# A change to a kernel

A Trainium2 kernel in raw Bass. Each change is traced through the code before it is run; then its result is given, and at the end why.

## The inputs

From the reference program:

~~~python
kernel_name = 'mk_metaformer_d1_conv_nhwc768_r2_e43b19'
~~~

The reference program's inputs, by name, type and shape:

~~~text
x: float32 [4, 32, 32, 384]
L0_conv_in_proj_w: float32 [384, 384]
L0_conv_conv_w: float32 [192, 1, 3, 3]
L0_conv_conv_b: float32 [192]
L0_conv_x_proj_w: float32 [4, 56, 192]
L0_conv_dt_projs_w: float32 [4, 192, 24]
L0_conv_dt_projs_b: float32 [4, 192]
L0_conv_A_logs: float32 [768, 16]
L0_conv_Ds: float32 [768]
L0_conv_out_norm_g: float32 [192]
L0_conv_out_norm_b: float32 [192]
L0_conv_out_proj_w: float32 [384, 192]
L0_ffn_Wg: float32 [8, 384]
L0_ffn_bg: float32 [8]
L0_ffn_W1: float32 [8, 469, 384]
L0_ffn_W2: float32 [8, 469, 384]
L0_ffn_W3: float32 [8, 384, 469]
~~~

## The kernel

This version passes the check below. Parts that the changes do not touch are left out, as marked.

~~~python
from contextlib import ExitStack
import concourse.bass as bass
from concourse import mybir
F32 = mybir.dt.float32
BF16 = mybir.dt.bfloat16
I32 = mybir.dt.int32
U32 = mybir.dt.uint32
ALU = mybir.AluOpType
ACT = mybir.ActivationFunctionType
AX_X = mybir.AxisListType.X
P = 128
NB, HH, WW, DM = 4, 32, 32, 384
L = HH * WW
DI, NS, R, ND = 192, 16, 24, 4
PAIRS = NB // 2
CG = 3
KC = DM // P
TT = L // P
HALF = 512
NE, F = 8, 469
# ... lines 21 to 26 left out
KORDER = (0, 2, 1, 3)
PREP = (2, 3, 0, 1)
ROW = DM + 3
MEAN, RSTD, NUM = DM, DM + 1, DM + 2
MAX_LOG = 80.5
F_LAST = F - (FC - 1) * P
def build(nc, x, w_in, conv_w, conv_b, w_xd, w_dt, bias_row, a_log, d_skip, ln_g, ln_b, w_out,
          w_gate, b_gate, w1, w2, w3, sel, ident_d, half_ones, tri_d, out):
    ctx = ExitStack()
    with ctx:
# ... lines 37 to 40 left out
        def sems(*ns):
            return [sem(n) for n in ns]
# ... lines 43 to 46 left out
        ident = sb("ident", [P, P])
# ... lines 48 to 51 left out
        one = sb("one", [P, 1])
        small = sb("small", [P, 16, 6])
        mv = sb("mv", [P, 16, 2])
        rstd = sb("rstd", [P, 16])
        gate = sb("gate", [P, TILES, NE])
        wg = sb("wg", [P, KC, NE])
# ... lines 58 to 60 left out
        ARENA = 51700
        arena = sb("arena", [P, ARENA])
# ... lines 63 to 68 left out
        GL = CG * L
        g3 = lambda ap: ap.rearrange("p (j l) -> p j l", j=CG)
        X = [carve(GL) for _ in range(U)]
        dA = [carve(GL) for _ in range(2)]
        delta, du = [None] * 2, [None] * 2
# ... lines 74 to 76 left out
        post_at = top[0]
# ... lines 78 to 86 left out
        wout = carve(CG * DM).rearrange("p (j m) -> p j m", j=CG)
# ... lines 88 to 90 left out
        dsk = carve(ND * CG).rearrange("p (k j) -> p k j", k=ND)
# ... lines 92 to 94 left out
        X3, dA3, delta3, du3 = ([g3(t) for t in ts_] for ts_ in (X, dA, delta, du))
        xc3, y3 = g3(xc), g3(y)
        xin = [X[b].rearrange("p (t c) -> p t c", t=TT) for b in range(2)]
        xnT = [dA[b].rearrange("p (k l) -> p k l", k=KC) for b in range(2)]
        padf = arena[:, 2 * GL:2 * GL + CG * PW * PW]
        pad = padf.rearrange("p (j h w) -> p j h w", j=CG, h=PW)
        acc3 = delta3[0]
        win = du[0][:, 0:KC * DM].rearrange("p (k m) -> p k m", k=KC)
        zs = arena[:, 10 * GL:11 * GL]
        zs3 = g3(zs)
# ... lines 105 to 110 stand in the diff
                 for i in range(2)]
        wxd = y[:, 0:CG * ND * P].rearrange("p (k j m) -> p k j m", k=ND, j=CG)
# ... lines 113 to 119 stand in the diff
        z2 = xc
        tn = [arena[:, xc_at + i * DM:xc_at + (i + 1) * DM] for i in range(4)]
        tnT = [arena[:, xc_at + (4 + i) * DM:xc_at + (5 + i) * DM].rearrange("p (k m) -> p k m", k=KC)
               for i in range(2)]
        top[0] = 0
        W1 = carve(KC * NE * F).rearrange("p (k n) -> p k n", k=KC)
        W2 = carve(KC * NE * F).rearrange("p (k n) -> p k n", k=KC)
        W3 = carve(FC * NE * DM).rearrange("p (k n) -> p k n", k=FC)
        assert top[0] <= post_at
        top[0] = trow0_at
        trow0f = carve(2 * TT * ROW)
        trow0 = trow0f.rearrange("p (t c) -> p t c", t=2 * TT)
        top[0] = max(top[0], late_at)
        iota_n = carve(NT)
        rev = carve(NE)
        hot = carve(TILES * NE).rearrange("p (t e) -> p t e", t=TILES)
# ... lines 136 to 140 left out
        base = carve(NE)
# ... lines 142 to 146 left out
        xn = [carve(DM) for _ in range(2)]
        xsT = [carve(KC * P).rearrange("p (k m) -> p k m", k=KC) for _ in range(2)]
        act1 = [carve(F) for _ in range(2)]
        hid = [carve(F) for _ in range(2)]
        hidT = [carve(FC * P).rearrange("p (k m) -> p k m", k=FC) for _ in range(2)]
        yo = [carve(DM) for _ in range(2)]
        pad_row = sb("pad_row", [P, ROW])
        gap = sb("gap", [P, 4])
        psum = ctx.enter_context(nc.psum_tensor("psum", [P, 8, HALF], F32))
        bank = [psum[:, i, :] for i in range(8)]
        Y3 = psum[:, 0:6, :].rearrange("p (j h) n -> p j (h n)", j=CG)
        V3 = [psum[:, 2 + 2 * j:4 + 2 * j, :].rearrange("p h n -> p (h n)") for j in range(CG)]
        s_const, s_consts2, s_padrow, s_setup, s_vset, s_alog = sems(
            "const_loaded", "late_const_loaded", "pad_row_ready", "setup_done", "dve_setup", "a_log_clamped")
        s_x = sems("x_loaded_0", "x_loaded_1")
# ... lines 162 to 170 stand in the diff
        s_bcps, s_bc, s_dA, s_dbu, s_scan, s_hc, s_xfree = sems(
            "bc_in_psum", "bc_ready", "dA_ready", "dbu_ready", "scan_done", "hc_ready", "x_slot_free")
        s_yrow, s_skip, s_ysum, s_mean, s_yc, s_sq, s_var2, s_std2, s_yn, s_yg, s_zld, s_yz = sems(
            "y_row_taken", "skip_added", "y_summed", "mean_in_psum", "yc_ready", "sq_ready", "var_in_psum",
            "std2_ready", "yn_ready", "yg_ready", "z_loaded", "yz_ready")
        s_xr = sems("x_again_0", "x_again_1")
        s_ops, s_t, s_tv, s_ts, s_cols, s_num, s_tn, s_tTps, s_tT, s_gps, s_gate, s_tst = sems(
            "out_in_psum", "t_ready", "t_var_ready", "t_std_ready", "row_columns", "row_numbers", "tn_ready",
            "tnT_in_psum", "tnT_ready", "gate_in_psum", "gate_ready", "t_stored")
        s_vch, s_ach, s_gch = sems("dve_chain", "act_chain", "pool_chain")
        s_wl, s_t0, s_hot, s_cum, s_slot, s_scat, s_zf = sems(
# ... lines 182 to 184 left out
        s_yst = sems("y_tile_stored_0", "y_tile_stored_1")
        s_gap, s_xnn, s_eTps, s_eT, s_h, s_sil, s_hid, s_hTps, s_hT, s_yps, s_yo = sems(
            "gap_written", "tile_normed", "xsT_in_psum", "xsT_ready", "hidden_in_psum", "silu_ready", "hidden_ready",
# ... lines 188 to 193 stand in the diff
        @block.sync
        def _(sp):
            def load_x(p):
# ... lines 197 to 200 left out
            sp.dma_start(ident[:, :], ident_d).then_inc(s_const, 16)
            sp.dma_start(xin[1], x[1].rearrange("(t q) c -> q t c", q=P)).then_inc(s_x[1], 16)
            sp.dma_start(win, w_in).then_inc(s_win, 16)
            for dst, src in ((mean_w[:, :], half_ones), (tri[:, :], tri_d), (selw[0:96], sel), (A, a_log),
                             (cw, conv_w), (cb, conv_b), (brow, bias_row), (dsk, d_skip), (lng, ln_g),
                             (lnb, ln_b), (wout, w_out), (wg[:, :, :], w_gate),
                             (bg[:, :], b_gate.partition_broadcast(P))):
                sp.dma_start(dst, src).then_inc(s_const, 16)
            for p in range(PAIRS):
                if p:
                    sp.wait_ge(s_ops, 16 * p)
                sp.dma_start(wxd, w_xd).then_inc(s_wprep, 16)
                sp.dma_start(wdt[0:64], w_dt).then_inc(s_wprep, 16)
                sp.wait_ge(s_z, 6 * (p + 1))
                if p:
                    sp.wait_ge(s_zld, 16 * p)
                    sp.wait_ge(s_tst, 16)
                sp.dma_start(z_dram, zs).then_inc(s_zst, 16)
                def store_steps(i):
                    sp.wait_ge(s_du, ND * p + i + 1)
                    sp.dma_start(step_dram[i, 0], delta[i]).then_inc(s_stepst[i], 16)
                    sp.dma_start(step_dram[i, 1], du[i]).then_inc(s_stepst[i], 16)
                for i, kk in enumerate(PREP):
                    sp.wait_ge(s_split, ND * p + i + 1)
                    for r, part in enumerate(parts[i % 2]):
# ... lines 226 to 229 left out
                for i in range(2):
                    sp.wait_ge(s_scan, (ND * p + i + 1) * SN + C_SCAN)
                    sp.wait_ge(s_stepst[i], 32 * (p + 1))
                    sp.dma_start(delta[i], step_dram[i, 0]).then_inc(s_steps[i], 16)
# ... lines 234 to 253 stand in the diff
            sp.dma_start(trow0f, t_dram).then_inc(s_t0, 16)
            for k in range(KC):
                sp.dma_start(W2[:, k, :], w2[k]).then_inc(s_wl, 16)
# ... lines 257 to 259 left out
            def load_rows(n, slot_):
                sp.dma_start(xs[slot_], sorted_in[bass.ds(n * P, P), :]).then_inc(s_xs[slot_], 16)
# ... lines 262 to 268 left out
        def _(g):
            g.memset(pad_row[:, 0:NUM], 0.0).then_inc(s_gch, 1)
            g.iota(pad_row[:, NUM:NUM + 1].bitcast(I32), [[0, 1]], base=TOK, channel_multiplier=0).then_inc(s_gch, 1)
# ... lines 272 to 278 left out
                g.dma_start(sorted_in[n * P:(n + 1) * P, :], pad_row[:, :]).then_inc(s_zf, 16)
            for p in range(PAIRS):
                if p:
# ... lines 282 to 287 stand in the diff
                    c = ND * p + kk
                    with g.Fori(0, NS // U) as i:
                        for u in range(U):
                            n = i * U + u
                            g.wait_ge(s_bc, n * 4 + (c * 4 * NS + 4 + C_BC))
                            for j in range(CG):
# ... lines 294 to 302 stand in the diff
                    g.tensor_tensor(y3[:, j, :], y3[:, j, :], g3(z2)[:, j, :], ALU.mult).then_inc(s_yz, 1)
            g.iota(iota_n, [[1, NT]], base=0, channel_multiplier=0, allow_small_or_imprecise_dtypes=True)\
             .then_inc(s_gch, 1)
            g.iota(rev, [[-1, NE]], base=NE, channel_multiplier=0, allow_small_or_imprecise_dtypes=True)\
# ... lines 307 to 313 stand in the diff
            g.wait_ge(s_t0, 16)
            for t in range(2 * TT):
                g.indirect_dma_start(sorted_in, bass.IndirectOffsetOnAxis(slot_u[:, t:t + 1], 0),
                                     trow0[:, t, :], None).then_inc(s_scat, 16)
            def store_rows(n, slot_):
                g.wait_ge(s_gap, n + 1)
                g.wait_ge(s_yo, n + 1)
                g.tensor_tensor(gap[:, slot_:slot_ + 1], one[:, :], one[:, :], ALU.mult).then_inc(s_gap, 1)
                g.indirect_dma_start(out, bass.IndirectOffsetOnAxis(xs[slot_][:, NUM:NUM + 1].bitcast(U32), 0),
# ... lines 323 to 330 left out
        def _(a):
            count = [0]
            def own(ins):
                count[0] += 1
                ins.then_inc(s_ach, 1)
                a.wait_ge(s_ach, count[0])
            a.sem_inc(s_bc, C_BC)
            for p in range(PAIRS):
                a.wait_ge(s_var, p + 1)
                a.activation(rstd[:, :], rstd[:, :], ACT.Sqrt).then_inc(s_std, 1)
# ... lines 341 to 347 left out
                for q in range(6):
                    a.wait_ge(s_proj, p * 12 + 6 + q + 1)
                    j, h = q // 2, q % 2
                    a.activation(zs3[:, j, h * HALF:(h + 1) * HALF], bank[2 + q], ACT.Silu).then_inc(s_z, 1)
                if p:
                    a.wait_ge(s_gps, 16 * p)
                for j in range(CG):
                    a.wait_ge(s_conv, p * CG + j + 1)
                    a.activation(xcT3[:, j, :].rearrange("p (w h) -> p w h", w=WW),
                                 acc3[:, j, :].rearrange("p (h w) -> p w h", w=WW), ACT.Silu).then_inc(s_xc, 1)
                for j in range(CG):
                    a.activation(xc3[:, j, :], acc3[:, j, :], ACT.Silu).then_inc(s_xc, 1)
                a.preload_act_table_set("natural_log_exp_and_others")
                if p == 0:
                    a.wait_ge(s_alog, 1)
# ... lines 363 to 371 stand in the diff
                        a.wait_ge(s_stack[par], 96 * (2 * p + 1))
                    for h in range(2):
                        cs = slice(h * HALF, (h + 1) * HALF)
# ... lines 375 to 393 stand in the diff
                    a.wait_ge(s_hc, n * CG + (c * SN + CG - U * CG + C_HC))
                    for h in range(2):
                        for q, dst in enumerate((Bs[u], Cs[u])):
                            a.wait_ge(s_bcps, n * 4 + (c * 4 * NS + 2 * h + q + 1))
                            a.activation(dst[:, h * HALF:(h + 1) * HALF], bank[6 + q], ACT.Copy).then_inc(s_bc, 1)
                def exps(kk, n, u):
                    c = ND * p + kk
                    for j in range(CG):
                        a.wait_ge(s_scan, n * CG + (c * SN + j + 1 - 2 * CG + C_SCAN))
                        a.activation(dA3[u % 2][:, j, :], delta3[steps_of(kk)][:, j, :], ACT.Exp,
                                     scale=A[:, KORDER[kk], j, n:n + 1] if isinstance(n, int)
                                     else A[:, KORDER[kk], j, bass.ds(n, 1)]).then_inc(s_dA, 1)
                a.wait_ge(s_zst, 16 * (p + 1))
                a.wait_ge(s_du, ND * (p + 1))
                a.wait_ge(s_stack[0], 192 * (p + 1))
                a.wait_ge(s_stack[1], 192 * (p + 1))
                copies(0, 0, 0)
                for kk in range(ND):
                    if kk >= 2:
# ... lines 413 to 419 stand in the diff
                        copies(kk, u + 1, (u + 1) % U)
                    with a.Fori(1, NS // U - 1) as i:
                        for u in range(U):
                            exps(kk, i * U + u, u)
                            copies(kk, i * U + u + 1, (u + 1) % U)
                    for u in range(U):
                        n = NS - U + u
                        exps(kk, n, u)
                        if n + 1 < NS:
                            copies(kk, n + 1, (u + 1) % U)
                        elif kk + 1 < ND:
                            copies(kk + 1, 0, 0)
                for h in range(2):
                    cs = slice(h * HALF, (h + 1) * HALF)
                    a.wait_ge(s_yc, 2 * p + h + 1)
                    a.activation(sq3[:, :, cs], y3[:, :, cs], ACT.Square).then_inc(s_sq, 1)
                for h in range(2):
                    a.wait_ge(s_var2, 2 * p + h + 1)
                    a.activation(std[:, h * HALF:(h + 1) * HALF], bank[2 + h], ACT.Sqrt, bias=eps5[:, :])\
                     .then_inc(s_std2, 1)
                for j in range(CG):
# ... lines 441 to 462 stand in the diff
            a.preload_act_table(ACT.Silu)
            with a.Fori(0, NT // 2 - 1) as i:
                for u in range(2):
# ... lines 466 to 471 left out
        def _(v):
            count = [0]
            def own(ins):
                count[0] += 1
                ins.then_inc(s_vch, 1)
                v.wait_ge(s_vch, count[0])
            v.memset(eps5[:, :], 1e-5)
            v.memset(one[:, :], 1.0).then_inc(s_vset, 1)
            v.sem_inc(s_dbu, C_DBU)
            v.sem_inc(s_scan, C_SCAN)
            v.sem_inc(s_xfree, C_X)
            for p in range(PAIRS):
# ... lines 484 to 491 left out
                v.tensor_scalar(rstd[:, :], mv[:, :, 1], 1e-6, None, ALU.add).then_inc(s_var, 1)
                v.wait_ge(s_std, p + 1)
                own(v.reciprocal(rstd[:, :], rstd[:, :]))
                for b in range(2):
                    for t in range(TT):
                        q = b * TT + t
                        v.tensor_scalar(xin[b][:, t, :], xin[b][:, t, :], mv[:, q, 0:1], rstd[:, q:q + 1],
                                        ALU.subtract, ALU.mult).then_inc(s_xn, 1)
# ... lines 500 to 505 left out
                for q in range(6):
                    j, h = q // 2, q % 2
                    v.wait_ge(s_proj, p * 12 + q + 1)
                    v.tensor_copy(pad[:, j, 1 + 16 * h:17 + 16 * h, 1:1 + WW],
                                  bank[2 + q].rearrange("p (h w) -> p h w", w=WW)).then_inc(s_xh, 1)
                v.wait_ge(s_xh, p * 6 + 6)
                for t in range(9):
                    dy, dx = t // 3, t % 3
                    for j in range(CG):
                        src = pad[:, j, dy:dy + HH, dx:dx + WW]
                        dst = acc3[:, j, :].rearrange("p (h w) -> p h w", w=WW)
                        if t == 0:
                            ins = v.tensor_scalar(dst, src, cw[:, j, 0:1], cb[:, j:j + 1], ALU.mult, ALU.add)
                        else:
                            ins = v.scalar_tensor_tensor(dst, src, cw[:, j, t:t + 1], dst, ALU.mult, ALU.add)
                        if t == 8:
                            ins.then_inc(s_conv, 1)
# ... lines 523 to 549 stand in the diff
                    c = ND * p + kk
                    if kk < 2:
                        v.wait_ge(s_du, ND * (p + 1))
                    else:
                        v.wait_ge(s_steps[kk - 2], 32 * (p + 1))
                    step = -1 if KORDER[kk] >= 2 else 1
                    with v.Fori(0, NS // U) as i:
                        for u in range(U):
                            n = i * U + u
                            v.wait_ge(s_bc, n * 4 + (c * 4 * NS + 3 + C_BC))
                            v.wait_ge(s_xfree, n + (c * NS + 1 - U + C_X))
                            v.tensor_tensor(X3[u], du3[steps_of(kk)], Bs[u][:, None, :].to_broadcast([P, CG, L]),
                                            ALU.mult).then_inc(s_dbu, 1)
                            v.wait_ge(s_dbu, n + (c * NS + 1 + C_DBU))
# ... lines 564 to 569 left out
                for j in range(CG):
                    ins = v.scalar_tensor_tensor(y3[:, j, :], xc3[:, j, :], dsk[:, 0, j:j + 1], y3[:, j, :],
# ... lines 572 to 574 left out
                v.wait_ge(s_xfree, ND * NS * (p + 1) + C_X)
                for j in range(CG):
                    v.tensor_tensor(y3[:, j, :].rearrange("p (h w) -> p h w", w=WW),
                                    Y3[:, j, :].rearrange("p (w h) -> p h w", w=WW),
                                    y3[:, j, :].rearrange("p (h w) -> p h w", w=WW), ALU.add).then_inc(s_ysum, 1)
                for h in range(2):
                    cs = slice(h * HALF, (h + 1) * HALF)
                    v.wait_ge(s_mean, 2 * p + 2)
                    v.tensor_tensor(y3[:, :, cs], y3[:, :, cs],
                                    bank[h][:, None, :].to_broadcast([P, CG, HALF]), ALU.subtract)\
                     .then_inc(s_yc, 1)
                v.wait_ge(s_std2, 2 * p + 2)
                own(v.reciprocal(std, std))
# ... lines 588 to 618 stand in the diff
                                bg[:, None, :].to_broadcast([P, 2 * TT, NE]), ALU.add).then_inc(s_gate, 1)
            v.wait_ge(s_gate, PAIRS)
            v.wait_ge(s_gch, 4)
            E3 = [P, TILES, NE]
            bc = lambda ap: ap[:, None, :].to_broadcast(E3)
            own(v.tensor_reduce(best, gate[:, :, :], AX_X, ALU.max))
            own(v.tensor_tensor(hot, gate[:, :, :], best[:, :, None].to_broadcast(E3), ALU.is_equal))
            own(v.tensor_tensor(hot, hot, bc(rev), ALU.mult))
            own(v.tensor_reduce(best, hot, AX_X, ALU.max))
            v.tensor_tensor(hot, bc(rev), best[:, :, None].to_broadcast(E3), ALU.is_equal).then_inc(s_hot, 1)
            v.wait_ge(s_cum, 2)
            inside = bank[3][:, 0:TILES * NE].rearrange("p (t e) -> p t e", e=NE)
            totals = bank[4][:, 0:TILES * NE].rearrange("p (t e) -> p t e", e=NE)
            for e in range(NE):
                ins = v.tensor_tensor_scan(pre[:, :, e], ones[:, 0:TILES], totals[:, :, e], 0.0, ALU.mult, ALU.add)
# ... lines 634 to 644 left out
            own(v.tensor_tensor(pre, pre, hot, ALU.mult))
            own(v.tensor_reduce(slot, pre, AX_X, ALU.add))
            v.tensor_copy(slot_u[:, :], slot).then_inc(s_slot, 1)
            own(v.tensor_tensor(cmp, iota_n[:, :, None].to_broadcast([P, NT, NE]),
                                ends[:, None, :].to_broadcast([P, NT, NE]), ALU.is_ge))
            own(v.tensor_reduce(ef, cmp, AX_X, ALU.add))
            own(v.tensor_scalar(ef, ef, float(NE - 1), None, ALU.min))
            v.tensor_copy(expert_i[:, :], ef).then_inc(s_slot, 1)
            v.wait_ge(s_scat, 16 * TILES)
            def norm(n, k, f):
                v.wait_ge(s_xs[k], f * 16 + 16)
                if not (isinstance(n, int) and n < 2):
                    v.wait_ge(s_eTps, n - 1)
                v.tensor_scalar(xn[k % 2], xs[k][:, 0:DM], xs[k][:, MEAN:MEAN + 1], xs[k][:, RSTD:RSTD + 1],
                                ALU.subtract, ALU.mult).then_inc(s_xnn, 1)
# ... lines 660 to 665 stand in the diff
                v.wait_ge(s_hTps, n + 1)
                v.tensor_copy(hidT[u][:, 0:FC - 1, :],
                              bank[5][:, 0:(FC - 1) * P].rearrange("p (k m) -> p k m", k=FC - 1)).then_inc(s_hT, 1)
                v.tensor_copy(hidT[u][0:F_LAST, FC - 1, :], bank[5][0:F_LAST, (FC - 1) * P:FC * P])\
                 .then_inc(s_hT, 1)
            def y_out(n, k, stored):
                u = k % 2
                v.wait_ge(s_yps, n + 1)
                if stored is not None:
                    v.wait_ge(s_yst[u], stored * 16)
                v.tensor_tensor(yo[u], bank[6 + u][:, 0:DM], xs[k][:, 0:DM], ALU.add).then_inc(s_yo, 1)
# ... lines 677 to 697 left out
        def _(pe):
# ... lines 699 to 701 left out
            for p in range(PAIRS):
                if p:
                    pe.wait_ge(s_tT, 16 * p)
                for b in range(2):
                    for k in range(KC):
                        for h in range(2):
                            q = (b * KC + k) * 2 + h
                            pe.wait_ge(s_xn, p * 16 + b * TT + 4 * h + 4)
                            if q >= 2:
                                pe.wait_ge(s_xT, p * 12 + q - 1)
                            for t in range(4):
                                ins = pe.transpose(bank[q % 2][:, t * P:(t + 1) * P],
                                                   xin[b][:, h * 4 + t, k * P:(k + 1) * P], ident[:, :])
# ... lines 715 to 719 left out
                for g in range(12):
# ... lines 721 to 723 left out
                    for b in range(2):
                        for k in range(KC):
                            ins = pe.matmul(bank[2 + g % 6][64 * b:64 * b + 64, :],
                                            win[:, k, j * 64:(j + 1) * 64],
# ... lines 728 to 753 stand in the diff
                    c = ND * p + kk
                    for h in range(2):
                        for q, st in enumerate((stackB[kk], stackC[kk])):
                            pe.wait_ge(s_bc, n * 4 + (c * 4 * NS + 2 * h + q - 1 + C_BC))
                            lhs = selw[0:96, n, :] if isinstance(n, int) else \
                                selw[0:96, bass.ds(n, 1), :].rearrange("k o m -> k (o m)")
                            pe.matmul(bank[6 + q], lhs, st[0:96, h * HALF:(h + 1) * HALF],
                                      start=True, stop=True).then_inc(s_bcps, 1)
                def sums(kk, n, u, last=False):
                    c = ND * p + kk
                    for j in range(CG):
                        pe.wait_ge(s_hc, n * CG + (c * SN + j + 1 + C_HC))
                        for h in range(2):
                            ins = pe.matmul(Y3[:, j, h * HALF:(h + 1) * HALF], ident[:, :],
                                            X3[u][:, j, h * HALF:(h + 1) * HALF], start=False, stop=last,
                                            skip_group_check=True)
                    ins.then_inc(s_xfree, 1)
# ... lines 771 to 776 left out
                pe.wait_ge(s_vread, CG * ND * (p + 1))
                pe.wait_ge(s_hi, 2 * ND * (p + 1))
# ... lines 779 to 781 left out
                spread(0, 0)
                spread(0, 1)
                for kk in range(ND):
# ... lines 785 to 787 left out
                    with pe.Fori(0, NS // U - 1) as i:
                        for u in range(U):
                            spread(kk, i * U + u + 2)
                            sums(kk, i * U + u, u)
                    for u in range(U):
# ... lines 793 to 803 stand in the diff
                        ins = pe.matmul(bank[h], mean_w[:, :], y3[:, j, h * HALF:(h + 1) * HALF],
                                        start=(j == 0), stop=(j == CG - 1))
                    ins.then_inc(s_mean, 1)
                for h in range(2):
                    pe.wait_ge(s_sq, 2 * p + h + 1)
                    for j in range(CG):
# ... lines 810 to 840 stand in the diff
            pe.matmul(bank[4][:, 0:TILES * NE], ones[:, :], hotf, start=True, stop=True).then_inc(s_cum, 1)
            pe.wait_ge(s_slot, 2)
            pe.wait_ge(s_scat, 16 * TILES)
            pe.wait_ge(s_wl, 16 * (2 * KC + FC))
            expert_reg = [pe.alloc_register("expert_even"), pe.alloc_register("expert_odd")]
            def fetch_expert(n, u):
                at = expert_i[0:1, n:n + 1] if isinstance(n, int) else expert_i[0:1, bass.ds(n, 1)]
                pe.reg_load(expert_reg[u], at)
            def expert(u):
                return pe.snap(expert_reg[u], min_val=0, max_val=NE - 1)
            def rows_T(n, u):
                pe.wait_ge(s_xnn, n + 1)
                if not (isinstance(n, int) and n == 0):
                    pe.wait_ge(s_eT, n)
# ... lines 855 to 868 stand in the diff
                if not (isinstance(n, int) and n == 0):
                    pe.wait_ge(s_hT, n * 2)
                for k in range(FC):
                    m = P if k < FC - 1 else F_LAST
                    ins = pe.transpose(bank[5][0:m, k * P:(k + 1) * P], hid[u][:, k * P:k * P + m], ident[:, :])
                ins.then_inc(s_hTps, 1)
            def down(n, u, e):
                pe.wait_ge(s_hT, n * 2 + 2)
                if not (isinstance(n, int) and n < 2):
                    pe.wait_ge(s_yo, n - 1)
                for k in range(FC):
                    m = P if k < FC - 1 else F_LAST
                    ins = pe.matmul(bank[6 + u][:, 0:DM], hidT[u][0:m, k, :], W3[0:m, k, bass.ds(e * DM, DM)],
                                    start=(k == 0), stop=(k == FC - 1))
# ... lines 883 to 899 stand in the diff
            with pe.Fori(0, (NT - 4) // 2) as i:
                tile_step(i * 2 + 3, 1)
                tile_step(i * 2 + 4, 0)
            tile_step(NT - 1, 1, more=False)
            hidden_T(NT - 1, 1)
            down(NT - 1, 1, expert(1))
def kernel(**inputs):
# ... lines 907 to 920 left out
    for k in range(ND):
        for j in range(CG):
            for b in range(2):
                rows = slice(64 * b, 64 * b + 64)
# ... lines 925 to 969 left out
~~~

## The check

Each version is built for the chip and then run in the instruction-level simulator with its race detector on. The run must end, and the outputs must be finite and agree with the reference within bounds. A version can fail by a data race, a semaphore race, a deadlock, NaN or inf, wrong values, a read of memory that it has not written, or a refusal by the build. The simulator fills memory that was never written with NaN and refuses most reads of bytes that still belong to an earlier tile.

## Change 1, to the kernel above

~~~diff
--- before.py
+++ after.py
@@ -105,6 +105,7 @@
         xcT, xcT3 = X[0], X3[0]
         E = [X[1], X[2]]
         one_e = X[3]
+        ln_e = arena[:, post_at:post_at + GL]
         xd = [dA[0][:, 0:L], dA[0][:, L:2 * L]]
         res = dA[0][:, 2 * L:3 * L]
         parts = [[dA[1][:, (3 * i + r) * (L // 2):(3 * i + r + 1) * (L // 2)].bitcast(BF16) for r in range(3)]
@@ -113,7 +114,8 @@
         wdt = y[:, CG * ND * P:2 * CG * ND * P].rearrange("p (k j m) -> p k j m", k=ND, j=CG)
         top[0] = post_at
         trow = carve(2 * TT * ROW).rearrange("p (t c) -> p t c", t=2 * TT)
-        sq = trow.rearrange("p t c -> p (t c)")[:, TT * ROW:TT * ROW + GL]
+        row_of = trow.rearrange("p (t b) c -> p t b c", b=2)
+        sq = du[1]
         sq3 = g3(sq)
         std = carve(L)
         trow0_at = top[0]
@@ -162,9 +164,9 @@
         s_var, s_std, s_xn, s_xTps, s_xT, s_win, s_proj, s_xh, s_z, s_zst, s_pad, s_conv, s_xc = sems(
             "var_ready", "std_ready", "xn_ready", "xT_in_psum", "xT_ready", "win_loaded", "proj_in_psum",
             "xh_ready", "z_ready", "z_stored", "pad_cleared", "conv_done", "xc_ready")
-        s_wprep, s_xdps, s_xd, s_hi, s_split, s_vps, s_e, s_ln, s_u, s_vread, s_delta, s_du = sems(
-            "prep_weights", "xd_in_psum", "xd_ready", "hi_ready", "split_ready", "dt_in_psum", "exp_ready",
-            "ln_ready", "one_plus_e_ready", "dt_read", "delta_ready", "du_ready")
+        s_wprep, s_xdps, s_xd, s_hi, s_split, s_vps, s_abs, s_e, s_ln, s_u, s_vread, s_relu, s_delta, s_du = sems(
+            "prep_weights", "xd_in_psum", "xd_ready", "hi_ready", "split_ready", "dt_in_psum", "abs_ready",
+            "exp_ready", "ln_ready", "one_plus_e_ready", "dt_read", "relu_ready", "delta_ready", "du_ready")
         s_stack = sems("stack_loaded_0", "stack_loaded_1")
         s_stepst = sems("step_stored_0", "step_stored_1")
         s_steps = sems("step_loaded_0", "step_loaded_1")
@@ -188,6 +190,7 @@
             "hiddenT_in_psum", "hiddenT_ready", "y_tile_in_psum", "y_tile_ready")
         C_BC, C_DBU, C_SCAN, C_HC, C_X = 2, U, 2 * CG, U * CG, U
         N_CONST = 17
+        GROUPS = 2 * TT // 4
         SN = CG * NS
         steps_of = lambda kk: kk % 2
         block = ctx.enter_context(nc.Block())
@@ -234,20 +237,20 @@
                     sp.dma_start(du[i], step_dram[i, 1]).then_inc(s_steps[i], 16)
                 sp.wait_ge(s_xfree, ND * NS * (p + 1) + C_X)
                 def x_again(b):
-                    sp.dma_start(trow[:, b * TT:(b + 1) * TT, 0:DM],
+                    sp.dma_start(row_of[:, :, b, 0:DM],
                                  x[2 * p + b].rearrange("(t q) c -> q t c", q=P)).then_inc(s_xr[b], 16)
                 x_again(0)
+                x_again(1)
                 sp.wait_ge(s_skip, p + 1)
                 sp.wait_ge(s_zst, 16 * (p + 1))
                 sp.dma_start(z2, z_dram).then_inc(s_zld, 16)
                 if p + 1 < PAIRS:
                     load_x(p + 1)
-                sp.wait_ge(s_var2, 2 * (p + 1))
-                x_again(1)
                 if p + 1 < PAIRS:
-                    sp.wait_ge(s_cols, p + 1)
+                    sp.wait_ge(s_cols, GROUPS * (p + 1))
                     sp.wait_ge(s_num, p + 1)
                     sp.dma_start(t_dram, trow.rearrange("q t c -> q (t c)")).then_inc(s_tst, 16)
+            sp.wait_ge(s_var2, 2 * PAIRS)
             for k in range(KC):
                 sp.dma_start(W1[:, k, :], w1[k]).then_inc(s_wl, 16)
             sp.wait_ge(s_gps, 16 * PAIRS)
@@ -282,6 +285,9 @@
                     g.memset(padf, 0.0).then_inc(s_pad, 1)
                 for i, kk in enumerate(PREP):
                     c = ND * p + i
+                    g.wait_ge(s_relu, c + 1)
+                    g.wait_ge(s_ln, c + 1)
+                    g.tensor_tensor(delta[i % 2], delta[i % 2], ln_e, ALU.add).then_inc(s_delta, 1)
                     g.wait_ge(s_delta, c + 1)
                     g.tensor_tensor(du[i % 2], delta[i % 2], xc if kk < 2 else xcT, ALU.mult).then_inc(s_du, 1)
                 for kk in range(ND):
@@ -294,9 +300,9 @@
                                 g.wait_ge(s_scan, n * CG + (c * SN + j + 1 + C_SCAN))
                                 g.tensor_tensor(X3[u][:, j, :], X3[u][:, j, :], Cs[u], ALU.mult)\
                                  .then_inc(s_hc, 1)
-                g.wait_ge(s_var2, 2 * (p + 1))
-                g.iota(trow[:, :, NUM].bitcast(I32), [[P, 2 * TT]], base=p * 2 * L, channel_multiplier=1)\
-                 .then_inc(s_num, 1)
+                g.wait_ge(s_xfree, ND * NS * (p + 1) + C_X)
+                g.iota(row_of[:, :, :, NUM].bitcast(I32), [[P, TT], [L, 2]], base=p * 2 * L,
+                       channel_multiplier=1).then_inc(s_num, 1)
                 g.wait_ge(s_zld, 16 * (p + 1))
                 for j in range(CG):
                     g.wait_ge(s_yg, CG * p + j + 1)
@@ -307,7 +313,7 @@
              .then_inc(s_gch, 1)
             g.wait_ge(s_zf, 16 * NT)
             g.wait_ge(s_slot, 1)
-            g.wait_ge(s_cols, PAIRS)
+            g.wait_ge(s_cols, GROUPS * PAIRS)
             for t in range(2 * TT, TILES):
                 g.indirect_dma_start(sorted_in, bass.IndirectOffsetOnAxis(slot_u[:, t:t + 1], 0),
                                      trow[:, t - 2 * TT, :], None).then_inc(s_scat, 16)
@@ -363,9 +369,8 @@
                     own(a.activation(A, A, ACT.Exp))
                     own(a.mul(A, A, -1.0))
                 a.wait_ge(s_xc, 6 * (p + 1))
-                for i, kk in enumerate(PREP):
-                    c = ND * p + i
-                    par = i % 2
+                def xd_out(i):
+                    c, par = ND * p + i, i % 2
                     if i >= 2:
                         a.wait_ge(s_vps, 3 * (c - 1))
                         a.wait_ge(s_split, c - 1)
@@ -375,19 +380,26 @@
                         a.wait_ge(s_xdps, 2 * c + h + 1)
                         a.activation(xd[par][:, cs], bank[h], ACT.Identity, bias=brow).then_inc(s_xd, 1)
                         a.activation(parts[par][0][64:128, cs], bank[h][64:128, :], ACT.Copy).then_inc(s_hi, 1)
+                xd_out(0)
+                if p:
+                    a.wait_ge(s_tst, 16)
+                for i in range(ND):
+                    c, par = ND * p + i, i % 2
                     if i >= 2:
-                        a.wait_ge(s_delta, c - 1)
-                        a.wait_ge(s_stepst[par], 32 * (p + 1))
+                        a.wait_ge(s_relu, c - 1)
                     for j in range(CG):
                         a.wait_ge(s_vps, 3 * c + j + 1)
-                        ins = a.activation(g3(E[par])[:, j, :], V3[j], ACT.Abs)
-                    own(ins)
+                        a.activation(g3(E[par])[:, j, :], V3[j], ACT.Abs).then_inc(s_abs, 1)
+                    if i + 1 < ND:
+                        xd_out(i + 1)
+                    a.wait_ge(s_abs, CG * (c + 1))
                     a.activation(E[par], E[par], ACT.Exp, scale=-1.0).then_inc(s_e, 1)
                     a.wait_ge(s_e, c + 1)
                     if i:
+                        a.wait_ge(s_relu, c)
                         a.wait_ge(s_delta, c)
                     a.activation(one_e, E[par], ACT.Identity, bias=one[:, :]).then_inc(s_u, 1)
-                    a.activation(delta[par], E[par], ACT.Ln, bias=one[:, :]).then_inc(s_ln, 1)
+                    a.activation(ln_e, E[par], ACT.Ln, bias=one[:, :]).then_inc(s_ln, 1)
                 def copies(kk, n, u):
                     c = ND * p + kk
                     a.wait_ge(s_dbu, n + (c * NS + 1 - U + C_DBU))
@@ -413,7 +425,7 @@
                         a.wait_ge(s_steps[kk - 2], 32 * (p + 1))
                     for u in range(U):
                         exps(kk, u, u)
-                        if kk == 2 and u == 0:
+                        if kk == 2 and u == 1:
                             a.wait_ge(s_xfree, (ND * p + 2) * NS + C_X)
                             for j in range(CG):
                                 a.activation(y3[:, j, :], Y3[:, j, :], ACT.Copy).then_inc(s_yrow, 1)
@@ -441,22 +453,25 @@
                     a.wait_ge(s_yn, CG * p + j + 1)
                     a.activation(y3[:, j, :], y3[:, j, :], ACT.Identity, bias=lnb[:, j:j + 1],
                                  scale=lng[:, j:j + 1]).then_inc(s_yg, 1)
-                a.wait_ge(s_tv, p + 1)
-                a.activation(rstd[:, :], rstd[:, :], ACT.Sqrt).then_inc(s_ts, 1)
-                for q in range(2 * TT):
-                    n = 16 * p + q
-                    a.wait_ge(s_tTps, n + 1)
-                    if q >= 2:
-                        a.wait_ge(s_gps, n - 1)
-                    a.activation(tnT[q % 2], bank[q % 2][:, 0:KC * P].rearrange("p (k m) -> p k m", k=KC),
-                                 ACT.Copy).then_inc(s_tT, 1)
+                for g in range(GROUPS + 1):
+                    if g < GROUPS:
+                        a.wait_ge(s_tv, GROUPS * p + g + 1)
+                        a.activation(rstd[:, 4 * g:4 * g + 4], rstd[:, 4 * g:4 * g + 4], ACT.Sqrt).then_inc(s_ts, 1)
+                    if g:
+                        for q in range(4 * g - 4, 4 * g):
+                            n = 16 * p + q
+                            a.wait_ge(s_tTps, n + 1)
+                            if q >= 2:
+                                a.wait_ge(s_gps, n - 1)
+                            a.activation(tnT[q % 2], bank[q % 2][:, 0:KC * P].rearrange("p (k m) -> p k m", k=KC),
+                                         ACT.Copy).then_inc(s_tT, 1)
             a.wait_ge(s_scat, 16 * TILES)
             def xsT_out(n, u):
                 a.wait_ge(s_eTps, n + 1)
                 a.activation(xsT[u], bank[0][:, 0:KC * P].rearrange("p (k m) -> p k m", k=KC), ACT.Copy)\
                  .then_inc(s_eT, 1)
             def silu(n, u):
-                a.wait_ge(s_h, n + 1)
+                a.wait_ge(s_h, n * 2 + 1)
                 a.activation(act1[u], bank[1 + u][:, 0:F], ACT.Silu).then_inc(s_sil, 1)
             xsT_out(0, 0)
             xsT_out(1, 1)
@@ -523,27 +538,34 @@
                     if t < 8:
                         own(ins)
                 lo = slice(64, 128)
-                for i, kk in enumerate(PREP):
-                    c = ND * p + i
-                    par = i % 2
+                def split(i):
+                    c, par = ND * p + i, i % 2
                     hi, mid, low = (t[lo] for t in parts[par])
                     v.wait_ge(s_xd, 2 * c + 2)
                     v.wait_ge(s_hi, 2 * c + 2)
                     if i >= 2:
                         v.wait_ge(s_stack[par], 96 * (2 * p + 1))
+                    if c:
+                        v.wait_ge(s_split, c)
                     own(v.tensor_tensor(res[lo], xd[par][lo], hi, ALU.subtract))
                     own(v.tensor_copy(mid, res[lo]))
                     own(v.tensor_tensor(res[lo], res[lo], mid, ALU.subtract))
                     v.tensor_copy(low, res[lo]).then_inc(s_split, 1)
+                split(0)
+                v.wait_ge(s_xc, 6 * (p + 1))
+                for i in range(ND):
+                    c, par = ND * p + i, i % 2
+                    if i >= 2:
+                        v.wait_ge(s_stepst[par], 32 * (p + 1))
+                    for j in range(CG):
+                        v.wait_ge(s_abs, CG * c + j + 1)
+                        v.tensor_scalar(delta3[par][:, j, :], V3[j], 0.0, None, ALU.max).then_inc(s_vread, 1)
+                    if i + 1 < ND:
+                        split(i + 1)
                     v.wait_ge(s_u, c + 1)
                     own(v.scalar_tensor_tensor(one_e, one_e, -1.0, E[par], ALU.add, ALU.subtract))
-                    v.wait_ge(s_ln, c + 1)
-                    for j in range(CG):
-                        ins = v.scalar_tensor_tensor(delta3[par][:, j, :], V3[j], 0.0, delta3[par][:, j, :],
-                                                     ALU.max, ALU.add)
-                        ins.then_inc(s_vread, 1)
                     v.wait_ge(s_vread, CG * (c + 1))
-                    v.tensor_tensor(delta[par], delta[par], one_e, ALU.subtract).then_inc(s_delta, 1)
+                    v.tensor_tensor(delta[par], delta[par], one_e, ALU.subtract).then_inc(s_relu, 1)
                 v.wait_ge(s_stack[0], 192 * (p + 1))
                 v.wait_ge(s_stack[1], 192 * (p + 1))
                 for kk in range(ND):
@@ -588,31 +610,36 @@
                 v.wait_ge(s_sq, 2 * p + 2)
                 for j in range(CG):
                     v.tensor_tensor(y3[:, j, :], y3[:, j, :], std, ALU.mult).then_inc(s_yn, 1)
-                for q in range(2 * TT + 1):
-                    if q < 2 * TT:
-                        if q % TT == 0:
-                            v.wait_ge(s_xr[q // TT], 16 * (p + 1))
-                        v.wait_ge(s_ops, 16 * p + q + 1)
-                        v.tensor_tensor(trow[:, q, 0:DM], bank[4 + q % 4][:, 0:DM], trow[:, q, 0:DM], ALU.add)\
-                         .then_inc(s_t, 1)
-                    if q:
-                        v.wait_ge(s_t, 16 * p + q)
-                        ins = v.bn_stats(small[:, q - 1, :], trow[:, q - 1, 0:DM])
-                own(ins)
-                for t in range(2 * TT):
-                    ins = v.bn_aggr(mv[:, t, :], small[:, t, :])
-                own(ins)
-                v.tensor_scalar(rstd[:, :], mv[:, :, 1], 1e-5, None, ALU.add).then_inc(s_tv, 1)
-                v.wait_ge(s_ts, p + 1)
-                own(v.reciprocal(rstd[:, :], rstd[:, :]))
-                v.tensor_copy(trow[:, :, MEAN], mv[:, :, 0])
-                v.tensor_copy(trow[:, :, RSTD], rstd[:, :]).then_inc(s_cols, 1)
+                for b in range(2):
+                    v.wait_ge(s_xr[b], 16 * (p + 1))
                 v.wait_ge(s_yz, CG * (p + 1))
-                for q in range(2 * TT):
-                    if q >= 4:
-                        v.wait_ge(s_tTps, 16 * p + q - 3)
-                    v.tensor_scalar(tn[q % 4], trow[:, q, 0:DM], mv[:, q, 0:1], rstd[:, q:q + 1],
-                                    ALU.subtract, ALU.mult).then_inc(s_tn, 1)
+                for g in range(GROUPS + 1):
+                    rows = range(4 * g, 4 * g + 4)
+                    if g < GROUPS:
+                        for q in rows:
+                            v.wait_ge(s_ops, 16 * p + q + 1)
+                            v.tensor_tensor(trow[:, q, 0:DM], bank[4 + q % 4][:, 0:DM], trow[:, q, 0:DM], ALU.add)\
+                             .then_inc(s_t, 1)
+                        for q in rows:
+                            v.wait_ge(s_t, 16 * p + q + 1)
+                            ins = v.bn_stats(small[:, q, :], trow[:, q, 0:DM])
+                        own(ins)
+                        for q in rows:
+                            ins = v.bn_aggr(mv[:, q, :], small[:, q, :])
+                        own(ins)
+                        v.tensor_scalar(rstd[:, 4 * g:4 * g + 4], mv[:, 4 * g:4 * g + 4, 1], 1e-5, None, ALU.add)\
+                         .then_inc(s_tv, 1)
+                    if g:
+                        before = slice(4 * g - 4, 4 * g)
+                        v.wait_ge(s_ts, GROUPS * p + g)
+                        own(v.reciprocal(rstd[:, before], rstd[:, before]))
+                        v.tensor_copy(trow[:, before, MEAN], mv[:, before, 0])
+                        v.tensor_copy(trow[:, before, RSTD], rstd[:, before]).then_inc(s_cols, 1)
+                        for q in range(4 * g - 4, 4 * g):
+                            if q >= 4:
+                                v.wait_ge(s_tTps, 16 * p + q - 3)
+                            v.tensor_scalar(tn[q % 4], trow[:, q, 0:DM], mv[:, q, 0:1], rstd[:, q:q + 1],
+                                            ALU.subtract, ALU.mult).then_inc(s_tn, 1)
                 v.wait_ge(s_gps, 16 * (p + 1))
                 v.tensor_tensor(gate[:, p * 2 * TT:(p + 1) * 2 * TT, :],
                                 bank[2][:, 0:2 * TT * NE].rearrange("p (t e) -> p t e", e=NE),
@@ -660,6 +687,7 @@
             def gated(n, k):
                 u = k % 2
                 v.wait_ge(s_sil, n + 1)
+                v.wait_ge(s_h, n * 2 + 2)
                 v.tensor_tensor(hid[u], act1[u], bank[3 + u][:, 0:F], ALU.mult).then_inc(s_hid, 1)
             def hidT_out(n, k):
                 u = k % 2
@@ -728,26 +756,29 @@
                                             xnT[b][:, k, h * HALF:(h + 1) * HALF], start=(k == 0), stop=(k == KC - 1))
                     ins.then_inc(s_proj, 1)
                 pe.wait_ge(s_wprep, 32 * (p + 1))
-                for i, kk in enumerate(PREP):
-                    k = KORDER[kk]
-                    c = ND * p + i
+                def xd_rows(i):
+                    kk, c = PREP[i], ND * p + i
                     src = xc3 if kk < 2 else xcT3
                     pe.wait_ge(s_xc, 6 * p + (6 if kk < 2 else 3))
                     if i:
                         pe.wait_ge(s_hi, 2 * c)
                     for h in range(2):
                         for j in range(CG):
-                            ins = pe.matmul(bank[h], wxd[:, k, j, :], src[:, j, h * HALF:(h + 1) * HALF],
+                            ins = pe.matmul(bank[h], wxd[:, KORDER[kk], j, :], src[:, j, h * HALF:(h + 1) * HALF],
                                             start=(j == 0), stop=(j == CG - 1))
                         ins.then_inc(s_xdps, 1)
-                    if i == 0:
-                        pe.wait_ge(s_z, 6 * (p + 1))
+                xd_rows(0)
+                pe.wait_ge(s_z, 6 * (p + 1))
+                for i in range(ND):
+                    c = ND * p + i
+                    if i + 1 < ND:
+                        xd_rows(i + 1)
                     pe.wait_ge(s_xd, 2 * c + 2)
                     for j in range(CG):
                         if i:
                             pe.wait_ge(s_vread, CG * (c - 1) + j + 1)
                         for h in range(2):
-                            ins = pe.matmul(bank[2 + 2 * j + h], wdt[0:64, k, j, :],
+                            ins = pe.matmul(bank[2 + 2 * j + h], wdt[0:64, KORDER[PREP[i]], j, :],
                                             xd[i % 2][0:64, h * HALF:(h + 1) * HALF], start=True, stop=True)
                         ins.then_inc(s_vps, 1)
                 def spread(kk, n):
@@ -793,11 +824,9 @@
                         n = NS - U + u
                         if n + 2 < NS:
                             spread(kk, n + 2)
-                        elif n + 2 == NS and kk + 1 < ND:
-                            spread(kk + 1, 0)
+                        elif kk + 1 < ND:
+                            spread(kk + 1, n + 2 - NS)
                         sums(kk, n, u, last=(kk % 2 == 1 and u == U - 1))
-                    if kk + 1 < ND:
-                        spread(kk + 1, 1)
                 pe.wait_ge(s_ysum, CG * (p + 1))
                 for h in range(2):
                     for j in range(CG):
@@ -810,31 +839,42 @@
                         ins = pe.matmul(bank[2 + h], mean_w[:, :], sq3[:, j, h * HALF:(h + 1) * HALF],
                                         start=(j == 0), stop=(j == CG - 1))
                     ins.then_inc(s_var2, 1)
+                def project(q):
+                    for w in range(2):
+                        if q >= 4:
+                            pe.wait_ge(s_t, p * 16 + q + w - 3)
+                    for j in range(CG):
+                        for b in range(2):
+                            ins = pe.matmul(bank[4 + (q + b) % 4][:, 0:DM],
+                                            y3[64 * b:64 * b + 64, j, q // 2 * P:(q // 2 + 1) * P],
+                                            wout[64 * b:64 * b + 64, j, :], start=(j == 0), stop=(j == CG - 1))
+                            if j == CG - 1:
+                                ins.then_inc(s_ops, 1)
+                def rows_to_channels(q):
+                    pe.wait_ge(s_tn, 16 * p + q + 1)
+                    if q >= 2:
+                        pe.wait_ge(s_tT, 16 * p + q - 1)
+                    for k in range(KC):
+                        ins = pe.transpose(bank[q % 2][:, k * P:(k + 1) * P], tn[q % 4][:, k * P:(k + 1) * P],
+                                           ident[:, :])
+                    ins.then_inc(s_tTps, 1)
+                def gates(q):
+                    pe.wait_ge(s_tT, 16 * p + q + 1)
+                    for k in range(KC):
+                        ins = pe.matmul(bank[2][:, q * NE:(q + 1) * NE], tnT[q % 2][:, k, :], wg[:, k, :],
+                                        start=(k == 0), stop=(k == KC - 1))
+                    ins.then_inc(s_gps, 1)
                 pe.wait_ge(s_yz, CG * (p + 1))
-                for q in range(2 * TT):
-                    b, t = q // TT, q % TT
-                    if q >= 4:
-                        pe.wait_ge(s_t, p * 16 + q - 3)
-                    for j in range(CG):
-                        ins = pe.matmul(bank[4 + q % 4][:, 0:DM], y3[64 * b:64 * b + 64, j, t * P:(t + 1) * P],
-                                        wout[64 * b:64 * b + 64, j, :], start=(j == 0), stop=(j == CG - 1))
-                    ins.then_inc(s_ops, 1)
-                for q in range(2 * TT + 1):
-                    if q < 2 * TT:
-                        pe.wait_ge(s_tn, 16 * p + q + 1)
-                        if q >= 2:
-                            pe.wait_ge(s_tT, 16 * p + q - 1)
-                        for k in range(KC):
-                            ins = pe.transpose(bank[q % 2][:, k * P:(k + 1) * P], tn[q % 4][:, k * P:(k + 1) * P],
-                                               ident[:, :])
-                        ins.then_inc(s_tTps, 1)
-                    if q >= 1:
-                        n = q - 1
-                        pe.wait_ge(s_tT, 16 * p + n + 1)
-                        for k in range(KC):
-                            ins = pe.matmul(bank[2][:, n * NE:(n + 1) * NE], tnT[n % 2][:, k, :], wg[:, k, :],
-                                            start=(k == 0), stop=(k == KC - 1))
-                        ins.then_inc(s_gps, 1)
+                for g in range(GROUPS + 1):
+                    if g < GROUPS:
+                        project(4 * g)
+                        project(4 * g + 2)
+                    if g:
+                        for q in range(4 * g - 4, 4 * g):
+                            rows_to_channels(q)
+                            if q:
+                                gates(q - 1)
+                gates(2 * TT - 1)
             pe.wait_ge(s_hot, 1)
             hotf = hot.rearrange("p t e -> p (t e)")
             pe.matmul(bank[3][:, 0:TILES * NE], tri[:, :], hotf, start=True, stop=True).then_inc(s_cum, 1)
@@ -855,14 +895,14 @@
                 for k in range(KC):
                     ins = pe.transpose(bank[0][:, k * P:(k + 1) * P], xn[u][:, k * P:(k + 1) * P], ident[:, :])
                 ins.then_inc(s_eTps, 1)
-            def hidden(n, u, e):
-                pe.wait_ge(s_eT, n + 1)
-                if not (isinstance(n, int) and n < 2):
-                    pe.wait_ge(s_hid, n - 1)
-                for w, bk in ((W1, bank[1 + u]), (W2, bank[3 + u])):
-                    for k in range(KC):
-                        ins = pe.matmul(bk[:, 0:F], xsT[u][:, k, :], w[:, k, bass.ds(e * F, F)],
-                                        start=(k == 0), stop=(k == KC - 1))
+            def hidden(w, bk, n, u, e):
+                if w is W1:
+                    pe.wait_ge(s_eT, n + 1)
+                    if not (isinstance(n, int) and n < 2):
+                        pe.wait_ge(s_hid, n - 1)
+                for k in range(KC):
+                    ins = pe.matmul(bk[:, 0:F], xsT[u][:, k, :], w[:, k, bass.ds(e * F, F)],
+                                    start=(k == 0), stop=(k == KC - 1))
                 ins.then_inc(s_h, 1)
             def hidden_T(n, u):
                 pe.wait_ge(s_hid, n + 1)
@@ -883,17 +923,18 @@
                 ins.then_inc(s_yps, 1)
             def tile_step(n, u, more=True):
                 e, e_before = expert(u), expert(1 - u)
-                hidden(n, u, e)
+                hidden(W1, bank[1 + u], n, u, e)
+                hidden_T(n - 1, 1 - u)
+                hidden(W2, bank[3 + u], n, u, e)
                 if more:
                     fetch_expert(n + 1, 1 - u)
-                hidden_T(n - 1, 1 - u)
-                if more:
                     rows_T(n + 1, 1 - u)
                 down(n - 1, 1 - u, e_before)
             fetch_expert(0, 0)
             rows_T(0, 0)
             rows_T(1, 1)
-            hidden(0, 0, expert(0))
+            hidden(W1, bank[1], 0, 0, expert(0))
+            hidden(W2, bank[3], 0, 0, expert(0))
             fetch_expert(1, 1)
             tile_step(1, 1)
             tile_step(2, 0)
~~~

### Trace

**1. Hunks.**
- Carving: adds `ln_e = arena[:, post_at:post_at + GL]`. `sq` moves from the second half of `trow` to `du[1]`. `row_of` views rows as (t b).
- Semaphores: adds `s_abs` and `s_relu`; `GROUPS = 4`.
- sync: both `x_again` run after `s_xfree`; `s_cols` counts 4 per pair; the `s_var2` wait moves before W1.
- gpsimd: adds `ln_e` into `delta`; the iota comes earlier with a new pattern.
- scalar: `xd_out` runs one direction ahead, Abs increments `s_abs`, Ln writes `ln_e`. The `y3` copy moves to `u == 1`. Sqrt and `tnT` copies go in groups.
- vector: `split` runs ahead, relu goes straight to `delta`, the tail runs in groups.
- tensor: `xd_rows` runs ahead, `spread(kk+1,1)` comes earlier, the output projection pairs rows, `hidden` is split with `s_h` counted twice.

**2. Where does `ln_e` lie?** GL = 3072, so it covers the first 3072 of `trow`'s 6192 columns. W1+W2+W3 take 11256+11256+12288 = 34800 columns (FC = 4 from `F_LAST`), and `assert top[0] <= post_at` puts `post_at` at 34800 or above. `zs` ends at 11·3072 = 33792, so `zs` is clear of it. Lines 78 to 86, which carve at `post_at`, are left out, so the early tenant of these columns is not shown. It cannot be a persistent constant, nor `xc` or `y`, because `trow` overwrites the columns while `tn` and `y3` are live. B/C copies would be safe: `copies(0,0,0)` follows `s_du >= ND*(p+1)`.

**3. `ln_e` against the old pair's `trow`.** At p=1 the first Ln follows `a.wait_ge(s_tst, 16)`, so the store to `t_dram` has landed. Vector reads of `trow` for `tn` precede `s_tn`, then PE's `s_tTps`, which ACT already waited on. Within a pair, Ln c waits `s_delta >= c`, so gpsimd has finished with the previous `ln_e`.

**4. Softplus chain, c=0, 2, 7.** Abs(j) increments `s_abs`; the vector relu waits `CG*c+j+1`, so ACT and DVE never read one bank together. PE rewrites `V3[j]` after `s_vread >= CG*(c-1)+j+1`, which implies Abs was done too. Relu(0) writes `delta[0]`, which is `acc3`: `v.wait_ge(s_xc, 6*(p+1))` closes that. Relu(2) rewrites `delta[0]` after `s_stepst[0] >= 32*(p+1)`. `E[par]` at c=2 waits `s_relu >= 1`, so the vector engine's direction-0 read is finished; ACT's own Ln(0) is covered by `s_delta >= 1`, awaited at c=1. `one_e` waits `s_relu >= c`. At c=7, gpsimd waits 8 on `s_relu` and on `s_ln`, adds, increments `s_delta` to 8, then makes `du`. The sum remains max + ln − correction, only reassociated.

**5. Can the look-ahead lock?** PE: rows(0), rows(1) after `s_hi >= 2`, dt(0), rows(2) after `s_hi >= 4`, dt(1). ACT: out(0), Abs(0) after dt(0), out(1), Exp(0), Ln(0), Abs(1), out(2). Out(2) wants `s_vps >= 3`, `s_split >= 1` and the parity-0 stack; all come from direction 0. DVE: split(0), relu(0), split(1), relu(1), split(2), then relu(2) wanting the step store of direction 0. Part of sync's loop is left out. The old ACT wait for that store preceded split(3), so the store cannot sit behind split(3)'s wait; split(2) now comes before relu(2). `s_du >= 1` needs Ln(0) and relu(0) only. No cycle appears. `res` is guarded by `s_split >= c`, and banks 0 and 1 by `s_hi`.

**6. `sq` in `du[1]`.** The vector engine's last `du[1]` read precedes `s_yc`, which ACT waits on before Square; the step reload was awaited through `s_steps[1]`. PE's read ends at `s_var2`, awaited by ACT before `s_std2`, so the next pair's `du[1]` write by gpsimd, behind `s_relu`, follows it. W3 could cover it, but loads after W2, which follows the `s_gps` wait.

**7. Early `x_again(1)` and iota.** Both wait for `s_xfree` to reach all sums, so readers of the scan's B/C data and earlier spreads on PE are complete. DMA fills columns 0 to 383; iota fills `NUM`, disjoint. The iota value is t·128 + b·1024 + p·2048 + partition, and the out view is [P,8,2]: it matches `x[2p+b]` with q = 2t+b. Gate columns, `slot_u` and `trow` all index by q, so routing is consistent. `t_dram` waits `s_cols >= 4(p+1)` and `s_num`.

**8. Scan boundary.** At n=14 PE runs `spread(kk+1,0)`, at n=15 `spread(kk+1,1)`, then sums(15). The latter spread needs copies(kk+1,0), which wants dbu and hc of element 12 and exps(kk,15), none of which needs sums(15). At kk=2 ACT does exps(2,0), copies(2,1), exps(2,1), then waits for all kk=1 sums; exps(2,1) needs only the scan of kk=1's n=15. The wait protecting Y3 is among left-out lines 785 to 787, but the `s_yrow` increment still needs no kk=2 sum.

**9. Tail groups, g=0, 2, 4.** `project(8)` and `project(10)` wait `s_t` up to 8, so rows 4 to 7 have left banks 4 to 7. The pair b=0/1 accumulates in different banks, so `start` clears nothing of the other, and the two row tiles never share a bank. DVE g=2 takes `s_ops` up to 12, publishes `s_tv`=3, then waits `s_ts`=2, which ACT gave at g=1. It then writes `tn` for rows 4 to 7, waiting `s_tTps` up to 4 from PE's g=1. ACT g=2 waits `s_tv`=3, then copies rows 4 to 7; the row 7 copy wants `s_gps` 6, meaning gates(5), which PE issues after transposing row 6. At g=4 no new rows exist and gates(15) closes outside the loop. `tn` overlays `z2`, and `v.wait_ge(s_yz, ...)` stands before it. The slices of `rstd` are disjoint between ACT and DVE.

**10. `s_ops` reuse.** Sync reloads `wxd` into `y` at `s_ops >= 16`; the sixteenth increment is on the last b=1 matmul, so `y3` is free.

**11. Expert tail.** W1(n) waits `s_hid >= n-1`, which frees both bank 1+u and bank 3+u; W2 comes later on PE. silu waits 2n+1, gated 2n+2. `hidden_T(n-1)` needs gated(n-1), whose W2 ran in the previous step. If DVE does gated(n) before hidT_out(n-1), it needs W2(n), hence hidden_T(n-1), hence hidT_out(n-2): no cycle. `fetch_expert` overwrites the other register after `e_before` is snapped, and `down` uses the snap.

**12. Operands.** gpsimd touches only SBUF (`delta`, `ln_e`); relu has one PSUM input, as the Trainium skill's PSUM page requires of VectorE and GpSimd.

**13. Weighing.** No fault was met. The riskiest access is `ln_e` over `trow`, closed by `a.wait_ge(s_tst, 16)`, `s_delta` and `s_du`; its early tenant is unprinted. The forecast is a pass.

Verdict before the run: it passes the check (chance of passing: 85 in 100).

### Result

The version passed the check.

## Why change 1 passed

A near version failed with a data race:

~~~text
RaceCondition: Single-core race (core 0)
WRITE(arena) without proper synchronization with prior op READ(arena) which is DVE instruction #93, but this WRITE is only synchronized with DVE instructions through #92.
Prior Instruction I-4748 : DVE TensorCopy wait:S[dve_chain]>=17 out=[dt.bfloat16@arena_set+6650368:[[103400, 64], [1, 1024]]] in=[dt.float32@arena_set+3323136:[[51700, 64], [1, 1024]]]  update:S[split_ready]++1
[cut]
~~~

From that version to this one:

~~~diff
--- before.py
+++ after.py
@@ -546,4 +546,6 @@
                     if i >= 2:
                         v.wait_ge(s_stack[par], 96 * (2 * p + 1))
+                    if c:
+                        v.wait_ge(s_split, c)
                     own(v.tensor_tensor(res[lo], xd[par][lo], hi, ALU.subtract))
                     own(v.tensor_copy(mid, res[lo]))
~~~

`res` is one buffer, rewritten by every `split`. Each `split` ends with a read, `v.tensor_copy(low, res[lo]).then_inc(s_split, 1)`, and starts with a write, `own(v.tensor_tensor(res[lo], xd[par][lo], hi, ALU.subtract))`.

In the kernel before the change, `own(v.scalar_tensor_tensor(one_e, ...))` stood between two directions, and its wait on `s_vch` covered the copy. The change issues `split(1)` after only `split(0)` and the three relu instructions, none of which waits on a vector completion that covers the copy. The added `v.wait_ge(s_split, c)` does: at c = 1 the copy of `split(0)` must have completed.

The near version lacks it. Its message names that copy: the input offset 3323136 − 64·51700 = 14336 = 4·3072 + 2·1024 = 12288 + 2048, which is `res`. The output resolves to `parts[0][2]`, and `dve_chain>=17` is too low for the second pair and for `split(2)`, whose copy stands behind at least 19 `own` calls in the printed lines. "Through #92" fits the preceding subtract, the last one waited for by `own`. The writer is not named; it is likely the first subtract of `split(1)`.

The rule comes from the message: on the vector engine, a write over bytes that an earlier instruction of that engine reads needs a wait that covers the read, or an explicit drain. The VectorE page warns of read-after-write on one engine and does not treat this write-after-read.

On a chip. No chip run of this version is shown, and a pass in the simulator leaves that open.

The trace in hindsight. The deciding words are in step 5: "`res` is guarded by `s_split >= c`". That is the right line, but stated in a clause without showing why `own` no longer sufficed; step 13 ranked `ln_e` as riskiest instead.

Step 8 is incomplete where it says "The latter spread needs copies(kk+1,0)". At n = 1, h = 1, q = 1 the `s_bc` wait adds 4 + 2 + 1 − 1 = 6, so two increments of `copies(kk+1,1)` are needed too. That is why `u == 1` matters: `copies(2,1)` now precedes the wait for all the sums. Step 5 is false in the word "only" of "`s_du >= 1` needs Ln(0) and relu(0) only": the first `s_relu` increment stands behind `split(1)` in the vector program, and so needs out(1) too; ACT issues out(1) before Exp(0), so no cycle follows.

Steps 2, 5, 6, 8 and 11 rest partly on left-out lines: the tenant of `post_at`, sync's order, the W3 load, the Y3 wait, the vector tile loop. The pass settles these for the simulator.

To carry over. When software pipelining moves one call ahead of another on the same engine, check each single scratch buffer they share: find which wait covered its last read in the old order, and whether any wait still stands between that read and the next write.
